# A change to a kernel

A Trainium2 kernel in raw Bass. Each change is traced through the code before it is run; then its result is given, and at the end why.

## The inputs

From the reference program:

~~~python
kernel_name = 'mk_gnn_resnorm_d1_gnn_r8_697fc6'
~~~

The reference program's inputs, by name, type and shape:

~~~text
x: float32 [6250, 256]
src: int32 [100000]
dst: int32 [100000]
L0_gnn_Wq: float32 [256, 256]
L0_gnn_bq: float32 [256]
L0_gnn_Wk: float32 [256, 256]
L0_gnn_bk: float32 [256]
L0_gnn_Wv: float32 [256, 256]
L0_gnn_bv: float32 [256]
L0_gnn_Wp: float32 [256, 256]
L0_gnn_bp: float32 [256]
L0_gnn_ln_g: float32 [256]
L0_gnn_ln_b: float32 [256]
L0_gnn_W1: float32 [1024, 256]
L0_gnn_b1: float32 [1024]
L0_gnn_W2: float32 [256, 1024]
L0_gnn_b2: float32 [256]
~~~

## The kernel

This version passes the check below. Parts that the changes do not touch are left out, as marked.

~~~python
import concourse.bass as bass
from concourse import mybir
from contextlib import ExitStack
P = 128
C, H = 256, 8
HD = C // H
HIDDEN = 4 * C
KC = C // P
FC = HIDDEN // P
ACC = C + H
TILES = 4
SLOTS = 8
HALF_TURN = SLOTS // 2
HALF = 16
WIN = 32
WINDOW_STARTS = (0, 10, 25, 41)
PAIR_TILES = 2 * TILES
# ... lines 18 to 26 left out
SB = 2 * P
X_SLOTS = 5
ST_SLOTS = 4
# ... lines 30 to 47 stand in the diff
    Q_UNITS = EARLY_Q + TURNS - 1
    Q_CHECKED = (PAIRS - 2) // 4
    ROWS = UNITS * SB
    KV_HALVES = sum(kv_halves(u) for u in range(UNITS))
    SUPERBLOCKS = -(-nodes // SB)
    FIRST_ROWS = nodes - (SUPERBLOCKS - 1) * SB
    WINDOWS = -(-nodes // P)
    CHECKED = PAIRS // 4
# ... lines 56 to 63 stand in the diff
    kv_dram = nc.dram_tensor("kv_rows", [KV_HALVES * P, 2 * C], f32).ap()
    q_dram = nc.dram_tensor("q_rows", [Q_UNITS * SB, C], f32).ap()
    agg_dram = nc.dram_tensor("agg_rows", [ROWS, ACC], f32).ap()
    ctx, early = ExitStack(), ExitStack()
    with ctx:
        def sb(name, shape, dt=f32, stack=ctx):
            return stack.enter_context(nc.sbuf_tensor(name, shape, dt))
        def sem(name):
            return ctx.enter_context(nc.semaphore(name))
        iota_row = sb("iota_row", [P, P])
        iota_col = sb("iota_col", [P, 1])
# ... lines 75 to 109 stand in the diff
        onehotT = sb("onehotT", [P, 4, 2 * P])
# ... lines 111 to 117 stand in the diff
        acc_sb = sb("acc_sb", [P, 4, ACC])
        agg_in = sb("agg_in", [P, 2, ACC])
# ... lines 120 to 127 left out
        hT = sb("hT", [P, KC, SB])
# ... lines 129 to 133 left out
        root = sb("root", [P, 4, 6])
        window_base = sb("window_base", [P, 1])
# ... lines 136 to 142 stand in the diff
        xT_parts = sb("xT_parts", [P, 2, 2, KC, SB], f32r, early)
        kv_out = sb("kv_out", [P, ST_SLOTS, 2, 2 * C], f32, early)
# ... lines 145 to 150 stand in the diff
        bank6 = ctx.enter_context(nc.psum_tensor("bank6", [P, 512], f32))
        bank7 = ctx.enter_context(nc.psum_tensor("bank7", [P, 512], f32))
        s_const = sem("constants_ready")
        s_ident = sem("ident_cleared")
        s_placer = sem("place_rows_ready")
# ... lines 156 to 162 stand in the diff
        s_w2 = sem("ffn2_weights_in")
        s_whi = sem("qkv_weights_hi")
        s_wlo = sem("qkv_weights_lo")
        s_bias = sem("bias_parts")
        s_lo = sem("bias_lo_row_in")
# ... lines 168 to 171 left out
        s_mm = sem("kv_projected")
# ... lines 173 to 185 left out
        s_tstart = sem("tile_starts_ready")
        s_start = sem("window_starts_ready")
# ... lines 188 to 193 stand in the diff
        s_qe = sem("q_rows_ready")
        s_prod = sem("prod_ready")
# ... lines 196 to 198 left out
        s_ev = sem("weighted_ready")
# ... lines 200 to 223 left out
        f_ev = sem("ffn1_biased")
# ... lines 225 to 254 left out
        s_gate_sp = sem("gate_sp")
        block = ctx.enter_context(nc.Block())
        def weight_part(t):
            return (slice(t, t + 1), slice(C, 3 * C)) if t < KC else (slice(0, KC), slice(0, C))
# ... lines 259 to 273 stand in the diff
                return TILES
            return sum((n // 2 * PAIR_TILES + 2 * t + n % 2) * P < EDGES for t in range(TILES))
        def pairs_needed(s):
            return min(4 * s + 3, PAIRS) if isinstance(s, int) else 4 * s + 3
        def general_tiles(eng, window_start=None, group_start=None, tile=None, window_end=None):
            with eng.Fori(0, WINDOWS) as w:
# ... lines 280 to 292 left out
        def on_general(eng, path):
            eng.wait_ge(s_flag, 1)
# ... lines 295 to 297 left out
        def gather_rows(rows, index):
            return nc.gpsimd.indirect_dma_start(
                out=rows, out_offset=None, in_=kv_dram,
                in_offset=bass.IndirectOffsetOnAxis(ap=index, axis=0))
# ... lines 302 to 309 left out
        def wv_transposes(bank=bank6):
            for a in range(2):
                for k in range(KC):
                    last = nc.tensor.transpose(bank[:, (a * KC + k) * P:(a * KC + k + 1) * P],
# ... lines 314 to 317 left out
        def bias_matmul(rows, col):
            cols = slice(col, col + rows.shape[1])
            nc.tensor.matmul(rows, one_rows[:], bias_rows[:, cols], start=True, stop=False)
        def out_projection():
            bias_matmul(bank6[:], 0)
            for a in range(2):
                for k in range(KC):
                    last = nc.tensor.matmul(bank6[:, a * C:(a + 1) * C],
# ... lines 326 to 332 left out
        def h_transposes():
            for k in range(KC):
                for a in range(2):
                    last = nc.tensor.transpose(bank7[:, k * SB + a * P:k * SB + (a + 1) * P],
                                               hn[:, a, k * P:(k + 1) * P], ident[:])
            return last
        def scale_hT():
            for k in range(KC):
                last = nc.scalar.activation(hT[:, k], bank7[:, k * SB:(k + 1) * SB], ACT.Identity,
                                            scale=lngb_sb[:, k, 0:1], bias=lngb_sb[:, k, 1:2])
            return last
        def ffn1_pair(pair, bank=bank7):
            for j in range(2):
                f = 2 * pair + j
                for k in range(KC):
                    last = nc.tensor.matmul(bank[:, j * SB:(j + 1) * SB],
# ... lines 349 to 351 left out
        def bias_pair(pair, bank=bank7):
            for j in range(2):
                f = 2 * pair + j
                last = nc.scalar.activation(hid[:, f], bank[:, j * SB:(j + 1) * SB], ACT.Identity,
# ... lines 356 to 359 left out
        def ffn2_part(fs, bank=bank6):
            if fs[0] == 0:
                bias_matmul(bank[:], 2 * C)
            for f in fs:
                for a in range(2):
                    last = nc.tensor.matmul(bank[:, a * C:(a + 1) * C], hid[:, f, a * P:(a + 1) * P],
# ... lines 366 to 370 left out
        def moments(tiles, step):
            rows = [(i, x2[:, i] if i < 2 else z[:, i - 2]) for i in range(tiles.start, tiles.stop)]
            step(*[nc.vector.bn_stats(stats[:, i], v) for i, v in rows])
            nc.vector.sem_inc(s_gate_dve, 1)
# ... lines 375 to 386 left out
        def scale_rows(to, rows, first, tiles=range(2)):
            for a in tiles:
                last = nc.scalar.activation(to[:, a], rows[:, a], ACT.Identity, scale=root[:, first + a, 0:1],
                                            bias=root[:, first + a, 5:6])
            return last
        def norm_rows(to, rows, first):
            for a in range(2):
                last = nc.vector.tensor_scalar(to[:, a], rows[:, a], mv[:, first + a, 0:1],
# ... lines 395 to 411 left out
        def _(sp):
# ... lines 413 to 421 left out
            def load_destination_rows(turn, t):
                cols = bass.ds(turn * (SLOTS * P) + t * (HALF_TURN * P), HALF_TURN * P)
                sp.dma_start(dst_rows[:, t], edge_dstT[:, cols]).then_inc(s_drow[t], 16)
# ... lines 425 to 427 left out
            load_weight(KC)
            sp.dma_start(bkv_sb[:], b_kv.broadcast_to([P, 2 * C])).then_inc(s_bq, 16)
            sp.dma_start(bq_sb[:], b_q.broadcast_to([P, C])).then_inc(s_bq, 16)
            for u in range(1, min(X_SLOTS, UNITS)):
# ... lines 432 to 437 stand in the diff
                load_destination_rows(0, t)
            for u in range(UNITS):
# ... lines 440 to 443 left out
                if u < EARLY_Q:
                    sp.wait_ge(s_qb, u + 1)
                    sp.dma_start(q_dram[u * SB:(u + 1) * SB, :].rearrange("(a p) n -> p a n", p=P), q_out[:, u])\
# ... lines 447 to 455 stand in the diff
            sp.wait_ge(s_qst, 16 * EARLY_Q)
            def pair_base(p):
                sp.sem_inc(s_gate_sp, 1)
                return sp.value_load(bases_sb[0:1, bass.ds(p, 1)], min_val=0, max_val=NODES - 1)
            def load_q_windows(p, slot):
# ... lines 461 to 463 left out
                for i in range(TILES):
                    sp.dma_start(qwin[WIN * i:WIN * (i + 1), slot], q_dram[bass.ds(base + WINDOW_STARTS[i], WIN), :])\
                        .then_inc(s_qwin[slot], 16)
            def load_next_rows(turn, t):
                sp.wait_ge(s_ohT, 4 * turn + 2 * t + 2)
                sp.sem_inc(s_gate_sp, 1)
# ... lines 470 to 476 stand in the diff
                    .then_inc(s_src[buffer], 16)
            def load_q_unit(turn):
                if exists(turn - 1, Q_UNITS - EARLY_Q):
                    sp.wait_ge(f_qm, turn)
                    sp.sem_inc(s_gate_sp, 1)
                sp.dma_start(xq_sb[:], xT[:, bass.ds((turn + EARLY_Q) * SB, SB)].rearrange("(k p) n -> p k n", p=P))\
                    .then_inc(f_xq, 16)
            def store_q_unit(turn):
                sp.wait_ge(f_qb, turn + 1)
                sp.sem_inc(s_gate_sp, 1)
                sp.dma_start(q_dram[bass.ds((turn + EARLY_Q) * SB, SB), :].rearrange("(a p) n -> p a n", p=P), q_next[:])\
                    .then_inc(f_qst, 16)
            def store_sums(p, slot):
                base = pair_base(p)
                sp.wait_ge(s_accc, p + 1)
                if exists(p - 1, PAIRS):
                    sp.sem_inc(s_gate_sp, 1)
                    sp.wait_ge(s_aggst, 16 * p)
                sp.sem_inc(s_gate_sp, 1)
# ... lines 496 to 504 stand in the diff
                if (turn, i) in ((0, 7), (1, 1)):
                    k = turn
                    sp.dma_start(w1_sb[:, k * HIDDEN:(k + 1) * HIDDEN], w1T[k * P:(k + 1) * P, :]).then_inc(s_w1, 16)
                if (turn, i) in ((1, 3), (1, 5)):
                    fs = slice((i // 4) * FC // 2 * P, (i // 4 + 1) * FC // 2 * P)
                    sp.dma_start(w2_sb[:, (i // 4) * FC // 2 * C:(i // 4 + 1) * FC // 2 * C]
                                 .rearrange("p (k n) -> p k n", k=FC // 2),
                                 w2T[fs, :].rearrange("(k p) n -> p k n", p=P)).then_inc(s_w2, 16)
            def load_node_sums(s):
                sp.wait_ge(s_aggst, 16 * pairs_needed(s))
                if exists(s - 1, SUPERBLOCKS):
                    sp.sem_inc(s_gate_sp, 1)
                    sp.wait_ge(f_wv, s)
                sp.sem_inc(s_gate_sp, 1)
                load_sums(s).then_inc(f_agg, 16)
            def load_node_x(s):
                if exists(s - 1, SUPERBLOCKS):
                    sp.wait_ge(f_xx, s)
                sp.sem_inc(s_gate_sp, 1)
                load_x(s).then_inc(f_x, 16)
            def load_last_x(s):
                sp.wait_ge(f_x, 16 * s)
                sp.wait_ge(f_qst, 16 * (Q_UNITS - EARLY_Q))
                sp.sem_inc(s_gate_sp, 1)
                load_x(s, q_next).then_inc(f_x, 16)
            def store_nodes(s):
                sp.wait_ge(f_out, s + 1)
                if exists(s - 1, SUPERBLOCKS):
                    sp.sem_inc(s_gate_sp, 1)
                    sp.wait_ge(f_st, 16 * s)
                sp.sem_inc(s_gate_sp, 1)
# ... lines 536 to 571 left out
            last = SUPERBLOCKS - 1
# ... lines 573 to 575 left out
            for a in range(2):
                sp.wait_ge(f_out, SUPERBLOCKS + a)
                first = (last - 1) * SB + FIRST_ROWS + a * P
                sp.dma_start(out[first:first + P, :], y_out[:, a]).then_inc(f_st, 16)
            sp.wait_ge(f_st, 16 * (SUPERBLOCKS + 1))
            def general():
                sp.sem_inc(g_turn, 1)
                def window(w):
                    sp.wait_ge(g_turn, w * (HALVES * HALF) + 1)
                    sp.sem_inc(s_gate_sp, 1)
                    sp.dma_start(qwin[:, 0], q_dram[bass.ds(w * P, P), :]).then_inc(g_q, 16)
                def group(n, g):
                    sp.wait_ge(g_turn, n * HALF + 1)
                    sp.sem_inc(s_gate_sp, 1)
                    sp.dma_start(src_sb[:, 0], edge_src[:, bass.ds(g * HALF, HALF)]).then_inc(g_src, 16)
                    sp.dma_start(g_dst_sb[:], edge_dst[:, bass.ds(g * HALF, HALF)]).then_inc(g_dst, 16)
                def store(w):
                    sp.wait_ge(g_turn, (w + 1) * (HALVES * HALF) + 1)
                    sp.sem_inc(s_gate_sp, 1)
                    sp.dma_start(agg_dram[bass.ds(w * P, P), :], acc_sb[:, 0]).then_inc(g_st, 16)
                    sp.wait_ge(g_st, 16 * (w + 1))
                    sp.sem_inc(s_gate_sp, 1)
                general_tiles(sp, window_start=window, group_start=group, window_end=store)
                def nodes(s):
                    if exists(s - 1, SUPERBLOCKS):
                        sp.wait_ge(g_out, 16 * s)
                        sp.sem_inc(s_gate_sp, 1)
# ... lines 603 to 605 left out
                    sp.sem_inc(s_gate_sp, 1)
# ... lines 607 to 611 left out
        def _(pool):
            nc.gpsimd.memset(ident[:], 0.0).then_inc(s_ident, 1)
# ... lines 614 to 625 left out
            for i in range(TILES):
# ... lines 627 to 630 left out
            nc.gpsimd.memset(one_rows[:].bitcast(f32), 1.0).then_inc(s_const, 1)
            pool.wait_ge(s_ident, 1)
# ... lines 633 to 638 stand in the diff
            def edges(turn, r, parity):
                for i in range(SLOTS):
                    n = SLOTS * turn + i
# ... lines 642 to 644 left out
                    if i % 4 == 0:
                        pool.wait_ge(s_src[buffer], 16 * (r + 1))
# ... lines 647 to 653 stand in the diff
            def general():
                def group(n, g):
                    pool.wait_ge(g_src, 16 * (n + 1))
                def tile(m, n, i):
                    pool.wait_ge(g_turn, m + 1)
                    pool.sem_inc(s_gate_pool, 1)
                    gather_rows(kv[:, 0, 0, :], src_sb[:, 0, i:i + 1]).then_inc(g_kv[i], 16)
# ... lines 661 to 663 left out
        def _(pe):
            def split_matmul(rows, terms):
                passes = [(l[i], r[j]) for i, j in ((0, 0), (0, 1), (1, 0)) for l, r in terms]
                for n, (lhsT, rhs) in enumerate(passes):
                    last = nc.tensor.matmul(rows, lhsT, rhs, start=(n == 0), stop=(n == len(passes) - 1))
                return last
            def first_rows(rows):
# ... lines 671 to 680 left out
                for k in range(KC):
                    last = nc.tensor.matmul(rows, x_lo[k], w_hi[k], start=False, stop=(k == KC - 1))
                return last
            for u in range(UNITS):
                if u:
                    pe.wait_ge(s_xlo, u + 1)
                for a in range(kv_halves(u)):
# ... lines 688 to 690 left out
                    if n == 0:
                        first_rows(quad[:, 0, :]).then_inc(s_mm, 1)
# ... lines 693 to 696 left out
                    ) for k in range(KC)]).then_inc(s_mm, 1)
# ... lines 698 to 701 left out
                if u == 0:
                    pe.wait_ge(s_whi, KC + 1)
                    pe.wait_ge(s_wlo, KC + 1)
                for a in range(2):
                    rows = (bank4, bank5)[u % 2][:, a * C:(a + 1) * C]
                    last = split_matmul(rows, [(
# ... lines 708 to 710 left out
                last.then_inc(s_qm, 1)
# ... lines 712 to 716 left out
            def q_rows(n, slot, p, uses):
                pe.wait_ge(s_qwin[slot // 2], 64 * uses)
                pe.wait_ge(s_ohT, p + 1)
# ... lines 720 to 722 left out
                for i in range(TILES):
                    rows = slice(WIN * i, WIN * (i + 1))
                    last = nc.tensor.matmul(quad[:, i, 0:C], onehotT[rows, slot // 2, cols], qwin[rows, slot // 2],
                                            start=True, stop=True)
                last.then_inc(s_qe, 1)
            def sums(n, slot, p):
                pe.wait_ge(s_ev, n + 1)
                if slot % 2 == 0 and exists(p - 1, PAIRS):
                    pe.wait_ge(s_accc, p)
                for i in range(TILES):
                    last = nc.tensor.matmul(bank4[WIN * i:WIN * (i + 1), 0:ACC],
                                            onehot[:, slot // 2, TILES * (slot % 2) + i, :], ev[:, slot % 4, i],
                                            start=(slot % 2 == 0 and (i > 0 or not exists(p - 1, PAIRS))),
                                            stop=(slot % 2 == 1), skip_group_check=(i == 0))
                last.then_inc(s_part, 1)
            def project_q(turn):
                pe.wait_ge(f_xq, 16 * (turn + 1))
                if exists(turn - 3, SUPERBLOCKS):
                    pe.wait_ge(f_z, turn - 2)
# ... lines 742 to 749 stand in the diff
                    pe.wait_ge(f_qb, s + 2)
                if exists(s - 2, SUPERBLOCKS):
                    pe.wait_ge(f_z, s - 1)
                wv_transposes().then_inc(f_wvT, 1)
            def project_out(s):
# ... lines 755 to 767 stand in the diff
                if pair == 0 and isinstance(s, int) and s == 0:
                    pe.wait_ge(s_w1, 32)
                if pair > 0:
                    pe.wait_ge(f_ev, 4 * s + pair)
                ffn1_pair(pair).then_inc(f_f1, 1)
            def ffn2(s, part):
                if part == 0 and isinstance(s, int) and s == 0:
# ... lines 775 to 781 left out
                last = ffn2_part(F2_PARTS[part])
                if part == 2:
                    last.then_inc(f_f2, 1)
            def edges(turn, r, parity):
                for i in range(SLOTS):
# ... lines 787 to 793 left out
                    if exists(n - 2, BATCHES):
                        sums(n - 2, (i - 2) % SLOTS, 4 * turn + (i - 2) // 2)
# ... lines 796 to 800 left out
            def node_steps(turn, i):
# ... lines 802 to 807 stand in the diff
                    transpose_wv(turn - 1)
# ... lines 809 to 816 left out
            pe.wait_ge(s_kvb, KV_HALVES)
            pe.wait_ge(s_qb, EARLY_Q)
            pe.wait_ge(s_chk, 8)
# ... lines 820 to 826 stand in the diff
            pe.wait_ge(f_gelu, s - 1)
# ... lines 828 to 848 left out
            pe.wait_ge(s_ev, BATCHES)
# ... lines 850 to 859 left out
            def general():
                def tile(m, n, i):
                    pe.wait_ge(g_oh, m + 1)
                    nc.tensor.transpose(bank4[:, 0:P], g_onehot[:], ident[:]).then_inc(g_ohT, 1)
# ... lines 864 to 869 left out
                def window(w):
                    pe.wait_ge(g_q, 16 * (w + 1))
                    pe.sem_inc(s_gate_pe, 1)
# ... lines 873 to 890 left out
        def _(act):
            def x_high(u):
                act.wait_ge(s_x[u % X_SLOTS], 16 * (u // X_SLOTS + 1))
                if u >= 2:
                    act.wait_ge(s_mm, 2 * u - 2)
                    act.wait_ge(s_qm, min(u - 1, EARLY_Q))
                nc.scalar.activation(xT_parts[:, u % 2, 0], xT_sb[:, u % X_SLOTS], ACT.Copy).then_inc(s_xhi, 1)
            def weight_high(t):
                ks, cols = weight_part(t)
                act.wait_ge(s_w[t], 16)
                nc.scalar.activation(wqkv_sb[:, 0, ks, cols], wqkv_in[:, ks, cols], ACT.Copy).then_inc(s_whi, 1)
            weight_high(0)
            x_high(0)
            for t in range(1, KC + 1):
# ... lines 905 to 910 stand in the diff
                    act.wait_ge(s_ohT, p)
                nc.scalar.activation(distance[:], dst_rows[:, slot // 2, slot % 2 * 2 * P:(slot % 2 + 1) * 2 * P],
                                     ACT.Abs, bias=minus_start[:, bass.ds(p, 1)]).then_inc(s_dist, 1)
# ... lines 914 to 916 left out
                nc.scalar.activation(onehotT[:, slot], distance[:], ACT.Relu, scale=-1.0, bias=one_col[:])                    .then_inc(s_ohT, 1)
            def exponent(n, slot):
                act.wait_ge(s_clip, n + 1)
                if exists(n - 1, BATCHES):
                    act.wait_ge(s_ev, n)
                if exists(n - 4, BATCHES):
                    act.wait_ge(s_part, n - 3)
                first = EX_COL + slot % 2 * TILES * H
# ... lines 925 to 928 left out
            def stage(p, slot):
# ... lines 930 to 932 left out
                nc.scalar.activation(staged[:, slot % 2], bank4[:, 0:ACC], ACT.Copy).then_inc(s_stc, 1)
            def copy_sums(p, slot):
                act.wait_ge(s_mrg, p + 1)
                if exists(p - 4, PAIRS):
                    act.wait_ge(s_aggst, 16 * (p - 3))
# ... lines 938 to 946 stand in the diff
                    act.wait_ge(f_hTp, c)
# ... lines 948 to 963 left out
            def ffn1_bias(s, pair):
# ... lines 965 to 967 left out
                bias_pair(pair).then_inc(f_ev, 1)
            def gelu(s, fs=range(FC)):
                act.wait_ge(f_ev, 4 * s + 4)
# ... lines 971 to 973 left out
            def last_gelus(s):
                act.wait_ge(f_f2, s)
                for f in range(FC):
                    act.wait_ge(f_f1, 4 * s + f // 2 + 1)
                    nc.scalar.activation(hid[:, f], quad[:, (2, 3, 0, 1)[f // 2], f % 2 * SB:(f % 2 + 1) * SB],
# ... lines 979 to 986 stand in the diff
                    copy_wv(turn - 1)
# ... lines 988 to 1014 left out
            act.wait_ge(s_kvb, KV_HALVES)
            act.wait_ge(s_qb, EARLY_Q)
            act.wait_ge(s_const, 9)
            nc.scalar.activation(bank5[:, IOTA_COL:IOTA_COL + WIN], iota_row[:, 0:WIN], ACT.Copy).then_inc(s_iota, 1)
            act.wait_ge(s_start, 1)
            act.wait_ge(s_rise, 2)
# ... lines 1021 to 1026 stand in the diff
            act.wait_ge(f_y, s)
            copy_wvT(bank4).then_inc(f_wvTc, 1)
# ... lines 1029 to 1039 left out
            def general():
                def tile(m, n, i):
                    act.wait_ge(g_ohT, m + 1)
                    nc.scalar.activation(onehotT[:, 0, 0:P], bank4[:, 0:P], ACT.Copy).then_inc(g_ohTc, 1)
# ... lines 1044 to 1062 left out
        def _(dve):
            def x_low(u):
                dve.wait_ge(s_xhi, u + 1)
                nc.vector.tensor_tensor(xT_parts[:, u % 2, 1], xT_sb[:, u % X_SLOTS],
                                        xT_parts[:, u % 2, 0].bitcast(f32), ALU.subtract).then_inc(s_xlo, 1)
            def add_biases(u):
                for a in range(kv_halves(u)):
                    n = 2 * u + a
                    dve.wait_ge(s_mm, n + 1)
# ... lines 1072 to 1105 left out
            def check_step(k):
# ... lines 1107 to 1111 left out
                if k == 1:
# ... lines 1113 to 1117 left out
                    nc.vector.tensor_tensor(by_pair(dloc[:]), by_pair(dloc[:]),
                                            tile_start[:].rearrange("p h i -> p (h i)").unsqueeze(1)
                                            .broadcast_to([P, PAIRS, PAIR_TILES]), ALU.subtract).then_inc(s_dloc, 1)
                if k == 2:
                    nc.vector.tensor_scalar(minus_start[:], bases_sb[:, 0:PAIRS], place_row[:], -1.0,
                                            ALU.add, ALU.mult).then_inc(s_start, 1)
                    nc.vector.tensor_tensor(base_rise[:], bases_sb[:, 1:PAIRS + 1], bases_sb[:, 0:PAIRS],
                                            ALU.subtract).then_inc(s_rise, 1)
# ... lines 1126 to 1133 left out
                if k == 5:
                    nc.vector.tensor_tensor(by_pair(beyond[:]), over_tiles(bases_sb[:, 1:PAIRS + 1]),
                                            by_pair(dst_sb[:]), ALU.subtract)
                    nc.vector.memset(parts[:, 2], -float(NO_NODE)).then_inc(s_chk, 1)
# ... lines 1138 to 1161 left out
            def set_flag():
# ... lines 1163 to 1168 left out
                nc.vector.tensor_tensor(slack[:, PAIRS + CHECKED:PAIRS + CHECKED + Q_CHECKED], q_ends[:],
                                        bases_sb[0:1, 5:PAIRS:4], ALU.subtract).then_inc(s_chk, 1)
# ... lines 1171 to 1177 left out
            def weight_low(t):
                ks, cols = weight_part(t)
                dve.wait_ge(s_whi, t + 1)
                nc.vector.tensor_tensor(wqkv_sb[:, 1, ks, cols], wqkv_in[:, ks, cols],
                                        wqkv_sb[:, 0, ks, cols].bitcast(f32), ALU.subtract).then_inc(s_wlo, 1)
            weight_low(0)
            x_low(0)
            for t in range(1, KC + 1):
                weight_low(t)
            x_low(1)
            dve.wait_ge(s_bq, 32)
            for u in range(UNITS):
# ... lines 1190 to 1195 stand in the diff
            def onehots(p, slot):
                if exists(p - 1, PAIRS):
# ... lines 1198 to 1200 left out
                nc.vector.tensor_tensor(onehot[:, slot],
                                        dloc[:, bass.ds(p * PAIR_TILES, PAIR_TILES)].unsqueeze(2)
                                        .broadcast_to([P, PAIR_TILES, WIN]),
                                        bank5[:, IOTA_COL:IOTA_COL + WIN].unsqueeze(1)
# ... lines 1205 to 1211 stand in the diff
                nc.vector.tensor_tensor(prod[:, slot % 2].rearrange("p (i c) -> p i c", c=C), kv[:, slot, :, 0:C],
                                        quad[:, :, 0:C], ALU.mult).then_inc(s_prod, 1)
            def scores(n, slot):
# ... lines 1215 to 1217 left out
                nc.vector.tensor_reduce(score[:, slot % 2], prod[:, slot % 2].rearrange("p (h d) -> p h d", d=HD),
# ... lines 1219 to 1225 left out
            def weight(n, slot):
                dve.wait_ge(s_exp, n + 1)
                first = EX_COL + slot % 2 * TILES * H
                nc.vector.tensor_tensor(ev[:, slot % 4, :, 0:C].rearrange("p i (h d) -> p i h d", d=HD),
# ... lines 1230 to 1232 left out
                                        ALU.mult).then_inc(s_ev, 1)
# ... lines 1234 to 1264 left out
            def output(s, bank=bank6):
                dve.wait_ge(f_f2, s + 1)
                dve.wait_ge(f_xx, s + 1)
# ... lines 1268 to 1277 stand in the diff
                def step(*instructions):
# ... lines 1279 to 1294 left out
            def node_steps(turn, i):
                if i == 1 and exists(turn - 2, SUPERBLOCKS):
                    residual_twice(turn - 2)
                if i == 2 and exists(turn, Q_UNITS - EARLY_Q):
# ... lines 1299 to 1306 stand in the diff
                if i == 6 and exists(turn - 1, SUPERBLOCKS):
                    norm_roots(turn - 1)
            def edges(turn, r, parity):
                for i in range(SLOTS):
                    n = SLOTS * turn + i
                    if exists(n - 1, BATCHES):
                        clip(n - 1, (i - 1) % SLOTS)
# ... lines 1314 to 1347 left out
            def general():
                dve.wait_ge(g_turn, 1)
                nc.vector.memset(window_base[:], -float(P)).then_inc(g_win, 1)
                def window(w):
# ... lines 1352 to 1359 left out
                    dve.sem_inc(s_gate_dve, 1)
                def group(n, g):
                    dve.wait_ge(g_dst, 16 * (n + 1))
                    nc.vector.tensor_tensor(g_dloc[:], g_dst_sb[:], window_base[:].broadcast_to([P, HALF]),
                                            ALU.subtract).then_inc(g_loc, 1)
                    dve.wait_ge(g_loc, n + 1)
                def tile(m, n, i):
# ... lines 1367 to 1387 left out
                    dve.sem_inc(s_gate_dve, 1)
                def stored(w):
                    dve.wait_ge(g_st, 16 * (w + 1))
                    dve.sem_inc(s_gate_dve, 1)
                general_tiles(dve, window_start=window, group_start=group, tile=tile, window_end=stored)
                def nodes(s):
# ... lines 1394 to 1415 left out
                    dve.sem_inc(s_gate_dve, 1)
                general_nodes(dve, nodes)
            on_general(dve, general)
def kernel(**inputs):
# ... lines 1420 to 1426 left out
    src = np.concatenate([a["src"], np.zeros(fill, a["src"].dtype)])
    dst = np.concatenate([a["dst"], np.full(fill, NO_NODE, a["dst"].dtype)])
    order = np.arange(EDGE_COLS).reshape(PAIRS, TILES, 2).transpose(0, 2, 1).reshape(-1)
    tiles_dst = dst.reshape(EDGE_COLS, P)[order]
    rows_dst = np.full((TURNS * SLOTS, TILES, P), NO_NODE, dst.dtype)
    rows_dst[:BATCHES] = tiles_dst.reshape(BATCHES, TILES, P)
    firsts = np.minimum(np.arange(PAIRS) * PAIR_TILES * P, EDGES - 1)
    bases = np.concatenate([np.zeros(1, dst.dtype), dst[firsts[1:]], np.full(1, NODES - 1, dst.dtype)])
# ... lines 1435 to 1445 stand in the diff
        "edge_src": np.concatenate([src.reshape(EDGE_COLS, P)[order].T, np.zeros((P, 4 * HALF), src.dtype)], axis=1),
        "edge_dst": tiles_dst.T,
        "edge_dstT": np.repeat(rows_dst.transpose(1, 0, 2).reshape(TILES, -1), WIN, axis=0),
# ... lines 1449 to 1452 left out
    arrays = {k: np.ascontiguousarray(v) for k, v in arrays.items()}
# ... lines 1454 to 1459 left out
~~~

## The check

Each version is built for the chip and then run in the instruction-level simulator with its race detector on. The run must end, and the outputs must be finite and agree with the reference within bounds. A version can fail by a data race, a semaphore race, a deadlock, NaN or inf, wrong values, a read of memory that it has not written, or a refusal by the build. The simulator fills memory that was never written with NaN and refuses most reads of bytes that still belong to an earlier tile.

## Change 1, to the kernel above

~~~diff
--- before.py
+++ after.py
@@ -30,18 +30,23 @@
 EARLY_Q = 2
 CHECK_FROM = 3
 CHECK_STEPS = 13
+BIAS_SPLIT = (14, 16, 18)
+X_TILE = TILES - 1
 EX_COL = 0
 IOTA_COL = 2 * TILES * H
 GENERAL_STEPS = 15 + FC + 2 * NORM_STEPS
 def configure(nodes, edges):
     global NODES, EDGES, BATCHES, PAIRS, TURNS, HALVES, EDGE_COLS, FULL_TILES, REST
     global UNITS, ROWS, SUPERBLOCKS, FIRST_ROWS, WINDOWS, CHECKED, Q_UNITS, Q_CHECKED, LAST_TILES
-    global KV_HALVES
+    global KV_HALVES, LOOPED, LOOP_FROM, X_TILES
     NODES, EDGES = nodes, edges
     HALVES = -(-edges // (P * HALF))
     BATCHES = HALVES * HALF // TILES
     PAIRS = BATCHES // 2
     TURNS = -(-(BATCHES + 3) // SLOTS)
+    LOOPED = max(TURNS - 7, 0) // 2
+    LOOP_FROM = 6 if LOOPED else TURNS - 1
+    X_TILES = [(turn, i) for turn in range(TURNS) for i in x_slots(turn)]
     EDGE_COLS = BATCHES * TILES
     FULL_TILES, REST = divmod(edges, P)
     UNITS = max(-(-(nodes + STORE_ROWS) // SB), EARLY_Q)
@@ -56,8 +61,19 @@
     LAST_TILES = FULL_TILES - (PAIRS - 1) * PAIR_TILES
 def kv_halves(u):
     return 1 if u * SB + P >= NODES else 2
+def x_slots(turn):
+    if not isinstance(turn, int) or LOOP_FROM <= turn < LOOP_FROM + 2 * LOOPED:
+        return (7,)
+    return (5, 7) if turn < 2 else ()
+def x_index(turn, i):
+    return X_TILES.index((turn, i)) if isinstance(turn, int) else turn + (X_TILES.index((LOOP_FROM, i)) - LOOP_FROM)
+def kv_done(turn, i):
+    if isinstance(turn, int):
+        return sum(16 * (TILES - (i in x_slots(u))) for u in range(turn + 1))
+    each = 16 * (TILES - (i in x_slots(turn)))
+    return turn * each + (kv_done(LOOP_FROM, i) - LOOP_FROM * each)
 configure(6250, 100000)
-def gnn_program(nc, xT, x, w_qkvT, b_kv, b_q, wpT, b_rows, ln_gb, w1T, b1, w2T, edge_src, edge_dst, edge_dstT,
+def gnn_program(nc, xT, x, x_src, w_qkvT, b_kv, b_q, wpT, b_rows, ln_gb, w1T, b1, w2T, edge_src, edge_dst, edge_dstT,
                 bases, out):
     f32, f32r, i32 = mybir.dt.float32, mybir.dt.float32r, mybir.dt.int32
     ALU, ACT, AX = mybir.AluOpType, mybir.ActivationFunctionType, mybir.AxisListType
@@ -75,35 +91,31 @@
         ident = sb("ident", [P, P])
         one_rows = sb("one_rows", [2, P], f32r)
         one_col = sb("one_col", [P, 1])
-        tile_start = sb("tile_start", [P, 2, TILES])
         place_row = sb("place_row", [P, 1])
         place = sb("place", [P, 2, P])
         minus_start = sb("minus_start", [P, PAIRS])
         node_ends = sb("node_ends", [1, CHECKED])
         q_ends = sb("q_ends", [1, Q_CHECKED])
-        wq_sb = sb("wq_sb", [P, KC * C])
+        wqkv_in = sb("wqkv_in", [P, KC, 3 * C])
         bq_sb = sb("bq_sb", [P, C])
         xq_sb = sb("xq_sb", [P, KC, SB])
         q_next = sb("q_next", [P, 2, C])
         wp_sb = sb("wp_sb", [P, KC * C])
         w1_sb = sb("w1_sb", [P, KC * HIDDEN])
         w2_sb = sb("w2_sb", [P, FC * C])
-        bias_in = sb("bias_in", [1, 4 * C])
-        bias_rows = sb("bias_rows", [2, 4 * C], f32r)
-        bias_lo = sb("bias_lo", [1, 4 * C], f32r)
+        bias_rows = sb("bias_rows", [2, 6 * C], f32r)
         lngb_sb = sb("lngb_sb", [P, KC, 2])
         b1_sb = sb("b1_sb", [P, FC])
         general_flag = sb("general_flag", [1, 1], i32)
         bases_sb = sb("bases_sb", [P, PAIRS + 1], i32)
-        dst_sb = sb("dst_sb", [P, EDGE_COLS], i32)
         dloc = sb("dloc", [P, EDGE_COLS])
-        beyond = sb("beyond", [P, EDGE_COLS])
         base_rise = sb("base_rise", [P, PAIRS])
         carry_all = sb("carry_all", [P, PAIRS])
-        parts = sb("parts", [P, 3, PAIR_TILES + 1])
         margins = sb("margins", [P, 6])
         least = sb("least", [1, 4])
         slack = sb("slack", [1, PAIRS + CHECKED + Q_CHECKED])
+        xg = sb("xg", [P, len(X_TILES), C])
+        xgT = sb("xgT", [P, KC, P])
         src_sb = sb("src_sb", [P, 4, HALF], i32)
         dst_rows = sb("dst_rows", [P, 2, HALF_TURN * P], i32)
         distance = sb("distance", [P, 2 * P])
@@ -111,7 +123,6 @@
         onehot = sb("onehot", [P, 4, PAIR_TILES, WIN])
         staged = sb("staged", [P, 2, ACC])
         qwin = sb("qwin", [P, 4, C])
-        prod = sb("prod", [P, 2, TILES * C])
         score = sb("score", [P, 2, TILES * H])
         clipped = sb("clipped", [P, 2, TILES * H])
         ev = sb("ev", [P, 4, TILES, ACC])
@@ -136,7 +147,13 @@
         g_dst_sb = sb("g_dst_sb", [P, HALF], i32)
         g_dloc = sb("g_dloc", [P, HALF])
         g_onehot = sb("g_onehot", [P, P])
-        wqkv_in = sb("wqkv_in", [P, KC, 3 * C], f32, early)
+        bias_in = sb("bias_in", [1, 6 * C], f32, early)
+        bias_lo = sb("bias_lo", [1, 6 * C], f32r, early)
+        dst_sb = sb("dst_sb", [P, EDGE_COLS], i32, early)
+        beyond = sb("beyond", [P, EDGE_COLS], f32, early)
+        parts = sb("parts", [P, 3, PAIR_TILES + 1], f32, early)
+        tile_start = sb("tile_start", [P, 2, TILES], f32, early)
+        x_src_sb = sb("x_src_sb", [P, len(X_TILES)], i32, early)
         wqkv_sb = sb("wqkv_sb", [P, 2, KC, 3 * C], f32r, early)
         bkv_sb = sb("bkv_sb", [P, 2 * C], f32, early)
         xT_sb = sb("xT_sb", [P, X_SLOTS, KC, SB], f32, early)
@@ -145,6 +162,7 @@
         q_out = sb("q_out", [P, EARLY_Q, 2, C], f32, early)
         early.close()
         kv = sb("kv", [P, SLOTS, TILES, 2 * C])
+        prod = sb("prod", [P, 2, TILES * C])
         quad = ctx.enter_context(nc.psum_tensor("quad", [P, 4, 512], f32))
         bank4 = ctx.enter_context(nc.psum_tensor("bank4", [P, 512], f32))
         bank5 = ctx.enter_context(nc.psum_tensor("bank5", [P, 512], f32))
@@ -156,7 +174,6 @@
         s_place = sem("places_ready")
         s_w = [sem(f"qkv_weights_in{t}") for t in range(KC + 1)]
         s_bq = sem("qkv_biases_in")
-        s_wq = sem("q_weights_in")
         s_rows = sem("node_rows_in")
         s_wp = sem("out_weights_in")
         s_w1 = sem("ffn1_weights_in")
@@ -188,6 +205,13 @@
         s_dist = sem("distances_ready")
         s_qwin = [sem(f"q_window_in{t}") for t in range(4)]
         s_kv = [sem(f"kv_in{t}") for t in range(SLOTS)]
+        s_xsrc = sem("x_sources_in")
+        s_xg = sem("x_rows_in")
+        s_xrow = sem("x_tile_copied")
+        s_xgT = sem("x_rows_transposed")
+        s_xgTc = sem("x_columns_copied")
+        s_xkvm = sem("x_rows_projected")
+        s_xkv = sem("x_kv_ready")
         s_oh = sem("onehots_ready")
         s_ohT = sem("transposed_onehots_ready")
         s_stc = sem("sums_staged")
@@ -259,15 +283,13 @@
         def exists(n, count):
             return 0 <= n < count if isinstance(n, int) else True
         def turns(eng, body):
-            looped = max(TURNS - 7, 0) // 2
-            first = 6 if looped else TURNS - 1
-            for turn in range(first):
+            for turn in range(LOOP_FROM):
                 body(turn, turn // 2, turn % 2)
-            if looped:
-                with eng.Fori(3, 3 + looped) as r:
+            if LOOPED:
+                with eng.Fori(LOOP_FROM // 2, LOOP_FROM // 2 + LOOPED) as r:
                     body(2 * r, r, 0)
                     body(2 * r + 1, r, 1)
-            for turn in range(first + 2 * looped, TURNS):
+            for turn in range(LOOP_FROM + 2 * LOOPED, TURNS):
                 body(turn, turn // 2, turn % 2)
         def gathered(n):
             if not isinstance(n, int) or n < SLOTS:
@@ -432,6 +454,7 @@
                 load_unit(u)
             sp.dma_start(dst_sb[:], edge_dst).then_inc(s_dst, 16)
             sp.dma_start(bases_sb[:], bases.broadcast_to([P, PAIRS + 1])).then_inc(s_dst, 16)
+            sp.dma_start(x_src_sb[:], x_src).then_inc(s_xsrc, 16)
             for h in range(min(4, HALVES)):
                 sp.dma_start(src_sb[:, h], edge_src[:, h * HALF:(h + 1) * HALF]).then_inc(s_src[h], 16)
             for t in range(2):
@@ -447,9 +470,10 @@
                         .then_inc(s_qst, 16)
                 if u + X_SLOTS < UNITS:
                     load_unit(u + X_SLOTS)
+                if u == min(BIAS_SPLIT[2], UNITS - 1):
+                    sp.wait_ge(s_bias, 2)
+                    sp.dma_start(bias_rows[1:2].bitcast(f32), bias_lo[:].bitcast(f32)).then_inc(s_lo, 16)
                 if u == EARLY_Q - 1:
-                    sp.dma_start(wq_sb[:].rearrange("p (k n) -> p k n", k=KC),
-                                 w_qkvT[:, 0:C].rearrange("(k p) n -> p k n", p=P)).then_inc(s_wq, 16)
                     sp.dma_start(bias_in[:], b_rows).then_inc(s_rows, 16)
                     sp.dma_start(lngb_sb[:], ln_gb).then_inc(s_rows, 16)
                     sp.dma_start(b1_sb[:], b1).then_inc(s_rows, 16)
@@ -470,7 +494,7 @@
                 load_destination_rows(turn + 1, t)
             def load_sources(turn, parity, t):
                 for b in range(4):
-                    sp.wait_ge(s_kv[4 * t + b], 64 * (turn + 1))
+                    sp.wait_ge(s_kv[4 * t + b], kv_done(turn, 4 * t + b))
                 sp.sem_inc(s_gate_sp, 1)
                 buffer = 2 * parity + t
                 sp.dma_start(src_sb[:, buffer], edge_src[:, bass.ds((2 * turn + (4 + t)) * HALF, HALF)])\
@@ -496,9 +520,6 @@
                 sp.dma_start(agg_dram[bass.ds(base, STORE_ROWS), :], acc_sb[FIRST_OUT:FIRST_OUT + STORE_ROWS, slot])\
                     .then_inc(s_aggst, 16)
             def load_weights(turn, i):
-                if (turn, i) == (0, 6):
-                    sp.wait_ge(s_bias, 2)
-                    sp.dma_start(bias_rows[1:2].bitcast(f32), bias_lo[:].bitcast(f32)).then_inc(s_lo, 16)
                 if (turn, i) == (0, 5):
                     sp.dma_start(wp_sb[:].rearrange("p (k n) -> p k n", k=KC),
                                  wpT.rearrange("(k p) n -> p k n", p=P)).then_inc(s_wp, 16)
@@ -633,6 +654,13 @@
             pool.wait_ge(s_placer, TILES)
             nc.gpsimd.affine_select(out=ident[:], in_=ident[:], compare_op=ALU.not_equal, fill=1.0,
                                     base=0, pattern=[[-1, P]], channel_multiplier=1).then_inc(s_const, 1)
+            pool.wait_ge(s_xsrc, 16)
+            for k in range(len(X_TILES)):
+                pool.wait_ge(s_mm, min(4 + 2 * k, KV_HALVES))
+                nc.gpsimd.indirect_dma_start(
+                    out=xg[:, k, :], out_offset=None, in_=x,
+                    in_offset=bass.IndirectOffsetOnAxis(ap=x_src_sb[:, k:k + 1], axis=0)).then_inc(s_xg, 16)
+            pool.wait_ge(s_lo, 16)
             for t in range(min(ST_SLOTS, UNITS)):
                 pool.wait_ge(s_kvst[t], 16 * (-(-(UNITS - t) // ST_SLOTS)))
             pool.wait_ge(s_qst, 16 * EARLY_Q)
@@ -647,7 +675,7 @@
                     if exists(n - SLOTS, BATCHES):
                         pool.wait_ge(s_ev, n - SLOTS + 1)
                     pool.sem_inc(s_gate_pool, 1)
-                    for t in range(gathered(n)):
+                    for t in range(X_TILE if i in x_slots(turn) else gathered(n)):
                         col = (i % 4) * TILES + t
                         gather_rows(kv[:, i, t, :], src_sb[:, buffer, col:col + 1]).then_inc(s_kv[i], 16)
             turns(pool, edges)
@@ -742,8 +770,24 @@
                 for a in range(2):
                     for k in range(KC):
                         last = nc.tensor.matmul(bank6[:, a * C:(a + 1) * C], xq_sb[:, k, a * P:(a + 1) * P],
-                                                wq_sb[:, k * C:(k + 1) * C], start=(k == 0), stop=(k == KC - 1))
+                                                wqkv_in[:, k, 0:C], start=(k == 0), stop=(k == KC - 1))
                 last.then_inc(f_qm, 1)
+            def transpose_x(turn, i):
+                if exists(turn - 2, SUPERBLOCKS):
+                    pe.wait_ge(f_ev, 4 * (turn - 1))
+                k = x_index(turn, i)
+                pe.wait_ge(s_xrow, k + 1)
+                if exists(k - 1, len(X_TILES)):
+                    pe.wait_ge(s_xkv, k)
+                for j in range(KC):
+                    last = nc.tensor.transpose(bank7[:, j * P:(j + 1) * P], distance[:, j * P:(j + 1) * P], ident[:])
+                last.then_inc(s_xgT, 1)
+            def project_x(turn, i):
+                pe.wait_ge(s_xgTc, x_index(turn, i) + 1)
+                bias_matmul(bank7[:], 4 * C)
+                for j in range(KC):
+                    last = nc.tensor.matmul(bank7[:], xgT[:, j], wqkv_in[:, j, C:3 * C], start=False, stop=(j == KC - 1))
+                last.then_inc(s_xkvm, 1)
             def transpose_wv(s):
                 pe.wait_ge(f_wv, s + 1)
                 if exists(s + 1, Q_UNITS - EARLY_Q):
@@ -755,13 +799,13 @@
                 pe.wait_ge(f_wvTc, s + 1)
                 if isinstance(s, int) and s == 0:
                     pe.wait_ge(s_wp, 16)
-                    pe.wait_ge(s_bias, 2)
-                    pe.wait_ge(s_lo, 16)
                 out_projection().then_inc(f_y, 1)
             def transpose_h(s):
                 pe.wait_ge(f_hn, s + 1)
                 if exists(s - 1, SUPERBLOCKS):
                     pe.wait_ge(f_ev, 4 * s)
+                if 7 in x_slots(s + 1):
+                    pe.wait_ge(s_xkv, x_index(s + 1, 7) + 1)
                 h_transposes().then_inc(f_hTp, 1)
             def ffn1(s, pair):
                 pe.wait_ge(f_hT, s + 1)
@@ -802,6 +846,10 @@
                 ends = isinstance(turn, int) and turn == TURNS - 1
                 if i <= 3 and exists(turn - 2, SUPERBLOCKS):
                     ffn1(turn - 2, i)
+                if i + 3 in x_slots(turn):
+                    transpose_x(turn, i + 3)
+                if i + 2 in x_slots(turn):
+                    project_x(turn, i + 2)
                 if i == 1 and exists(turn, Q_UNITS - EARLY_Q):
                     project_q(turn)
                 if i == 3 and exists(turn - 1, SUPERBLOCKS):
@@ -820,7 +868,8 @@
             nc.tensor.transpose(bank6[0:1, 0:P], margins[:, 4:5], ident[:]).then_inc(s_chkT, 1)
             pe.wait_ge(s_iota, 1)
             q_rows(0, 0, 0, 1)
-            pe.wait_ge(s_wq, 16)
+            pe.wait_ge(s_bias, 2)
+            pe.wait_ge(s_lo, 16)
             pe.wait_ge(s_chk, 11)
             turns(pe, edges)
             s = SUPERBLOCKS - 1
@@ -905,6 +954,9 @@
                 weight_high(t)
             for u in range(1, UNITS):
                 x_high(u)
+                if u == min(BIAS_SPLIT[0], UNITS - 1):
+                    act.wait_ge(s_rows, 16 * 3)
+                    nc.scalar.activation(bias_rows[0:1], bias_in[:], ACT.Copy).then_inc(s_bias, 1)
             def transposed_onehots(p, slot, uses):
                 act.wait_ge(s_drow[slot // 2], 16 * uses)
                 if exists(p - 1, PAIRS):
@@ -938,9 +990,22 @@
                 nc.scalar.activation(acc_sb[:, slot], bank4[:, 0:ACC], ACT.Copy).then_inc(s_accc, 1)
             def select_carry(p, slot):
                 nc.scalar.activation(place[:, slot % 2, 0:1], carry_all[:, bass.ds(p, 1)], ACT.Copy).then_inc(s_csel, 1)
-            def split_biases():
-                act.wait_ge(s_rows, 16 * 3)
-                nc.scalar.activation(bias_rows[0:1], bias_in[:], ACT.Copy).then_inc(s_bias, 1)
+            def copy_x_rows(turn, i):
+                act.wait_ge(s_ohT, 4 * turn + (i - 5) // 2 + 3)
+                nc.scalar.activation(distance[:], xg[:, bass.ds(x_index(turn, i), 1), :].rearrange("p k n -> p (k n)"),
+                                     ACT.Copy).then_inc(s_xrow, 1)
+            def copy_x_columns(turn, i):
+                k = x_index(turn, i)
+                act.wait_ge(s_xgT, k + 1)
+                if exists(k - 1, len(X_TILES)):
+                    act.wait_ge(s_xkvm, k)
+                nc.scalar.activation(xgT[:].rearrange("p k n -> p (k n)"), bank7[:, 0:KC * P], ACT.Copy)\
+                    .then_inc(s_xgTc, 1)
+            def copy_x_kv(turn, i):
+                act.wait_ge(s_xkvm, x_index(turn, i) + 1)
+                if exists(turn - 1, TURNS):
+                    act.wait_ge(s_ev, SLOTS * (turn - 1) + i + 1)
+                nc.scalar.activation(kv[:, i, X_TILE, :], bank7[:], ACT.Copy).then_inc(s_xkv, 1)
             def norm_h(c):
                 act.wait_ge(f_ln, NORM_STEPS * (c + 1))
                 if exists(c - 1, SUPERBLOCKS):
@@ -979,8 +1044,12 @@
                                          ACT.Gelu, bias=b1_sb[:, f:f + 1]).then_inc(f_tail, 1)
             def node_steps(turn, i):
                 ends = isinstance(turn, int) and turn == TURNS - 1
-                if i == 4 and isinstance(turn, int) and turn == 0:
-                    split_biases()
+                if i + 1 in x_slots(turn):
+                    copy_x_kv(turn, i + 1)
+                if i + 4 in x_slots(turn):
+                    copy_x_rows(turn, i + 4)
+                if i + 3 in x_slots(turn):
+                    copy_x_columns(turn, i + 3)
                 if i <= 3 and exists(turn - 2, SUPERBLOCKS):
                     ffn1_bias(turn - 2, i)
                 if i == 3 and exists(turn - 1, SUPERBLOCKS):
@@ -1021,6 +1090,7 @@
             act.wait_ge(s_place, 2)
             for p in range(2):
                 transposed_onehots(p, p, 1)
+            act.wait_ge(s_xg, 16 * len(X_TILES))
             turns(act, edges)
             s = SUPERBLOCKS - 1
             act.wait_ge(f_wvT, s + 1)
@@ -1190,6 +1260,10 @@
                 add_biases(u)
                 if u + 2 < UNITS:
                     x_low(u + 2)
+                if u == min(BIAS_SPLIT[1], UNITS - 1):
+                    dve.wait_ge(s_bias, 1)
+                    nc.vector.tensor_tensor(bias_lo[:], bias_in[:], bias_rows[0:1].bitcast(f32), ALU.subtract)\
+                        .then_inc(s_bias, 1)
                 for k in range(CHECK_STEPS):
                     if u == min(CHECK_FROM + k, UNITS - 1):
                         check_step(k)
@@ -1205,7 +1279,9 @@
                                         .broadcast_to([P, PAIR_TILES, WIN]),
                                         ALU.is_equal).then_inc(s_oh, 1)
             def products(n, slot, turn):
-                dve.wait_ge(s_kv[slot], 64 * turn + 16 * gathered(n))
+                dve.wait_ge(s_kv[slot], kv_done(turn, slot) - 16 * (TILES - gathered(n)))
+                if slot in x_slots(turn):
+                    dve.wait_ge(s_xkv, x_index(turn, slot) + 1)
                 dve.wait_ge(s_qe, n + 1)
                 if exists(n - 2, BATCHES):
                     dve.wait_ge(s_score, n - 1)
@@ -1268,10 +1344,6 @@
                 if exists(s - 1, SUPERBLOCKS):
                     dve.wait_ge(f_out, s)
                 output_sum(bank).then_inc(f_z, 1)
-            def split_biases():
-                dve.wait_ge(s_bias, 1)
-                nc.vector.tensor_tensor(bias_lo[:], bias_in[:], bias_rows[0:1].bitcast(f32), ALU.subtract)\
-                    .then_inc(s_bias, 1)
             def norm_tiles(c):
                 return slice(0 if exists(c, SUPERBLOCKS) else 2, 4 if exists(c - 2, SUPERBLOCKS) else 2)
             def norm_step(c, steps):
@@ -1299,8 +1371,6 @@
                     q_bias(turn)
                 if i == 3 and exists(turn - 1, SUPERBLOCKS):
                     normalise(turn - 1)
-                if i == 5 and isinstance(turn, int) and turn == 0:
-                    split_biases()
                 if i == 5 and exists(turn - 1, SUPERBLOCKS):
                     residual(turn - 1)
                     norm_moments(turn - 1)
@@ -1435,11 +1505,12 @@
     arrays = {
         "xT": np.concatenate([x.T, np.zeros((C, (Q_UNITS + 1) * SB - NODES), x.dtype)], axis=1),
         "x": x,
+        "x_src": src.reshape(EDGE_COLS, P)[order][[(SLOTS * turn + i) * TILES + X_TILE for turn, i in X_TILES]].T,
         "w_qkvT": np.concatenate([a[p + "Wq"], a[p + "Wk"], a[p + "Wv"]], axis=0).T,
         "b_kv": np.concatenate([a[p + "bk"], a[p + "bv"]])[None],
         "b_q": a[p + "bq"][None],
         "wpT": a[p + "Wp"].T,
-        "b_rows": np.concatenate([a[p + "bp"], a[p + "bp"], a[p + "b2"], a[p + "b2"]])[None],
+        "b_rows": np.concatenate([a[p + "bp"], a[p + "bp"], a[p + "b2"], a[p + "b2"], a[p + "bk"], a[p + "bv"]])[None],
         "ln_gb": np.stack([a[p + "ln_g"], a[p + "ln_b"]], axis=1).reshape(KC, P, 2).transpose(1, 0, 2),
         "w1T": a[p + "W1"].T, "b1": a[p + "b1"].reshape(FC, P).T,
         "w2T": a[p + "W2"].T,
~~~

### Trace

1. Diff in order.
- Constants: `BIAS_SPLIT`, `X_TILE` = 3, `LOOPED`, `LOOP_FROM`, `X_TILES`; helpers `x_slots`, `x_index`, `kv_done`; a new input `x_src`.
- SBUF: `wqkv_in` becomes permanent and replaces `wq_sb`. `bias_rows` grows to 6C. `xg` and `xgT` are added. `bias_in`, `bias_lo`, `dst_sb`, `beyond`, `parts`, `tile_start` and `x_src_sb` go to the early region. `prod` moves behind `kv`, over the early region.
- Semaphores: seven `s_x*` are added and `s_wq` is dropped.
- `turns` uses the global loop bounds.
- SP: loads `x_src`, waits by `kv_done`, and moves the `bias_lo` transfer to u = 18.
- Pool: gathers `xg`, waits on `s_lo`, and gathers three tiles at x slots.
- PE: `transpose_x` and `project_x` in bank7, a wait in `transpose_h`, and bias waits moved earlier.
- ACT: three x copies, an earlier bias copy, and a wait on `s_xg`.
- DVE: an earlier bias split, and `products` waits changed.
- Host: `x_src`, and `b_rows` with bk and bv.

2. Counts. HALVES = 49, BATCHES = 196, PAIRS = 98, TURNS = 25, LOOPED = 9, LOOP_FROM = 6. The loop covers turns 6 to 23. `X_TILES` holds (0,5), (0,7), (1,5), (1,7), then (6..23, 7): 22 entries. Symbolic `x_index` is turn + (4 - 6), giving 4 at turn 6 and 21 at turn 23. These indices agree with the list.

3. `kv_done` for slot 7: turns 0 and 1 give 96, turns 2 to 5 give 256, turn 6 gives 48, so 400. The symbolic form is 48·turn + 112: 400 at turn 6, 448 at turn 7, 1216 at turn 23. Pool issues three gathers there through `X_TILE if i in x_slots(turn)`. At turn 24, batches 194 and 195 gather three tiles, and `products` subtracts 16. The waits equal the increments.

4. Does `x_src` pick the right edges? `[order][(SLOTS * turn + i) * TILES + X_TILE]` is batch·4 + 3, the same column that Pool skips in `src_sb`. `w_qkvT` columns C:3C are K then V, and `b_rows` ends in bk, bv; `bias_matmul(bank7[:], 4 * C)` takes 512 columns, one whole bank. The values match the stored kv rows.

5. Who writes `wqkv_in[:, k, 0:C]` before `project_q`? It is loaded by weight part KC. ACT waits `s_w`, raises `s_whi`, and PE waits `s_whi` for KC + 1. Dropping `s_wq` leaves no gap. For bias rows PE waits `s_bias` 2 and `s_lo` 16 before `turns`.

6. Bias order: rows are requested by SP at u = 1, copied by ACT at u = 14, subtracted by DVE at u = 16, sent by SP at u = 18. Each later stage waits on the earlier one, and none of the earlier ones needs SP's u = 18. No cycle appears.

7. bank7 in a loop turn. PE `ffn1` runs at steps 0 to 3; `transpose_x` for slot 7 runs at step 4 and waits `f_ev` 4·(turn - 1), the last bias of superblock turn - 2. ACT copies columns at step 4, PE projects at step 5 after `s_xgTc`, ACT copies kv at step 6 after `s_xkvm`, and `transpose_h` waits `s_xkv`. In turns 0 and 1, slot 5 runs at steps 2, 3 and 4; slot 7's transpose waits `s_xkv` at k, raised by the first item of ACT's step 4. Every change of writer or reader has its wait.

8. Could the project or transpose chain deadlock? ACT step 4 waits on PE step 4, which needs ACT step 3; ACT step 6 needs PE step 5; DVE `products` of slot 7 comes later. Norm work of the same turn starts at DVE steps 5 and 6, so `transpose_h` should lie after step 5, though its exact line is omitted.

9. `distance` is reused. `copy_x_rows` waits `s_ohT` at 4·turn + 3 (slot 5, step 1) or + 4 (slot 7, step 3). PE then reads it, and ACT's `copy_x_columns` one step later waits `s_xgT`. The next `transposed_onehots` is safe if issued after that. The counts imply one pair per two steps, ready by steps 1 and 3; an odd-step placement ahead of `node_steps` fits. The deciding lines in ACT's `edges` are left out.

10. `xgT` is rewritten only after `s_xkvm` reaches k, so its earlier matmuls are done. kv tile 3 is rewritten only after `s_ev` reaches 8·(turn - 1) + i + 1, the last reader of that slot.

11. Early overlay. Offsets: `bias_in` 0, `bias_lo` 6144, `dst_sb` 12288, `beyond` 15424, `parts` 18560, `x_src_sb` about 18700, `kv_out` about 51556 to 67940, `q_out` to about 72036. kv is 65536 bytes and `prod` reaches 73728. Turn 0's ACT write to slot 7, tile 3 covers 63488 to 65536, inside `kv_out`. Do the stores finish first? PE step 5 follows `sums` waiting on `s_ev`, which follows `s_kv`, which follows Pool's `s_kvst` waits. They do. `prod` is likewise written after `s_kv`, hence after `s_qst` too.

12. `dst_sb`, `beyond` and `parts` are read by check steps at u = 3 to 15 on DVE, ahead of `add_biases` for later units, whose results feed the stores that Pool awaits. The Trainium skill calls VectorE's queue strict FIFO, so those reads precede the kv gathers. `bias_lo` closes by Pool's `s_lo`.

13. `x_src_sb` lies under kv slot 2, tile 1. Pool does not wait `s_xg` before its kv gathers; ACT does. Is the index read still open? The x gathers precede the kv gathers in Pool's stream, and the Trainium skill says the Q7 cores compute the descriptors of such transfers, so offsets are consumed at generation. The last x gather is issued at `s_mm` 46 and Pool then waits for all stores. That gives distance but no semaphore for the index read; a detector that holds the operand until completion would flag it. This stays a possible race.

14. Space. Permanent bytes change by about +6900, and the overlaid end by +8192, so the peak grows by about 15 KiB. The printed permanent tensors sum to roughly 114 KiB; with hidden tensors guessed at 22 KiB and the 72 KiB overlay, the total nears 208 KiB. Lines 120 to 133 are mostly omitted, so the total cannot be formed.

15. Operands: ACT reads bank7 and writes fp32 SBUF; PE writes bank7 in groups of `start` then `start=False`; Pool touches SBUF and DRAM only. All are legal.

16. Weighing: counts, banks and semaphore chains close on the printed lines. The riskiest access is the kv gather over `x_src_sb`, closed only by Pool's issue order; next come the omitted space total and the `distance` placement. The forecast is a pass, with a data race as the main alternative.

Verdict before the run: it passes the check (chance of passing: 69 in 100).

### Result

The version failed with a data race.

~~~text
RaceCondition: Single-core race (core 0)
WRITE(kv) without proper synchronization with prior op READ(x_src_sb) that updates x_rows_in to 16, but this WRITE only waited on x_rows_in >= 0. The current op is SDMA packets on SWDGE queue 0 (qPoolDynamic) engines 0,1,2,3,4,5,6,7,8,9,10,11,12,13,14,15 (#31 on engine 0).
Prior Instruction I-2840 :  PL DMACopy out=[dt.float32@xg_set:[[5632, 128], [1, 256]]] in=[dt.float32@x_set:[[256, 6250], [1, 256]], dt.int32@x_src_sb_set:[[22, 128], [1, 1]], R[Pool_last_index_2838]] queue=qPoolDynamic mode=Copy oob_is_err=True cce_op=AluOpType.bypass single_packet=False ant_dge_precooked=False  update:S[x_rows_in]+=16
Current Instruction I-2964 :  PL DMACopy out=[dt.float32@kv_set+4608:[[16384, 128], [1, 512]]] in=[dt.float32@kv_rows_set:[[512, 6272], [1, 512]], dt.int32@src_sb_set+9:[[64, 128], [1, 1]], R[Pool_last_index_2962]] queue=qPoolDynamic mode=Copy oob_is_err=True cce_op=AluOpType.bypass single_packet=False ant_dge_precooked=False  update:S[kv_in2]+=16
~~~

## Trying a fix

Step 13 found this: I-2840 is the `xg` gather still reading `x_src_sb`, I-2964 the `kv` gather at offset 4608, slot 2 tile 1, and `x_rows_in >= 0` is Pool's missing `s_xg` wait. Pool must count all 22 gathers, 352, before its first `kv` gather.

~~~diff
--- before.py
+++ after.py
@@ -661,4 +661,5 @@
                     out=xg[:, k, :], out_offset=None, in_=x,
                     in_offset=bass.IndirectOffsetOnAxis(ap=x_src_sb[:, k:k + 1], axis=0)).then_inc(s_xg, 16)
+            pool.wait_ge(s_xg, 16 * len(X_TILES))
             pool.wait_ge(s_lo, 16)
             for t in range(min(ST_SLOTS, UNITS)):
~~~

The total of 352 is reached only when every index read has ended, so each later `kv` gather, and whatever waits on it, follows those reads. The 22 gathers need only `s_xsrc` and `s_mm`, neither of which depends on `kv`, so no deadlock arises. No bytes are added, and the build already passed. The main remaining risk is the reuse of `distance` from step 9, whose deciding lines are left out. Chance of passing: 82 in 100.

The patched version passed the check.

The run confirms that the added `s_xg` wait orders all 22 index reads before the `kv` gathers; the patched version was not run on a chip. The patch cures the fault and keeps the whole change. It gives up only the chance that late `xg` gathers overlap the first `kv` gathers. The pass found no fault in the reuse of `distance`, whose deciding lines are left out. No printed line shows another place to mend.

## Why change 1 failed

By the Trainium skill's DMA page, the order between DMAs is the completion semaphore. Within one ring a later write does follow an earlier read, but here the message names SDMA packets only for the `kv` gather's write, and holds the read of `x_src_sb` open until `x_rows_in` reaches 16. Before the change no gather took its indices from the early region: `src_sb` was, and is, permanent.

Whether a chip would be harmed is unclear. That the Q7 cores generate the descriptors does not settle when the index is read, and the unrelated waits make a late read unlikely.

The trace in hindsight. Step 13 found the exact overlap ("`x_src_sb` lies under kv slot 2, tile 1") and saw that Pool does not wait on `s_xg`. It then reasoned that "offsets are consumed at generation" and left a "possible race", although it added that a detector holding the operand until completion would flag it. That Q7 cores build the descriptors does not show that an index read has finished before a later gather writes. The rule that a gather's index tensor counts as being read until that gather's completion should have decided the case.

The printed code showed it: `.then_inc(s_xg, 16)` is the gather's only completion signal, and its only waiter was ACT. For the other early tensors that steps 11 and 12 checked, the trace found a chain that ends in a semaphore Pool waits on; this one had none.

Step 16 calls the access "closed only by Pool's issue order" and still forecasts a pass, against step 13's own "no semaphore for the index read". Step 14's "roughly 114 KiB" is a slip of units: the printed permanent tensors sum to about 114,000 bytes, which is about 111 KiB. Its growth of about +6900 bytes for the permanent tensors holds.

To carry over. When an indirect gather's index tensor moves into memory that a later DMA overwrites, look for a wait on that gather's own completion semaphore that the overwrite follows, either on the queue that issues the overwrite or on another engine whose later semaphore that queue waits for. A wait by another engine that the overwrite does not follow, or issue order alone on the same queue, does not close it.
